# A change to a kernel

A Trainium2 kernel in Tile. Each change is traced through the code before it is run; then its result is given, and at the end why.

## The inputs

From the reference program:

~~~python
kernel_name = 'mk_sandwich_d2_jaxref_r8_bb7b89'
~~~

The reference program's inputs, by name, type and shape:

~~~text
L0_attn_hidden_states: float32 [4, 512, 256]
L0_attn_in_proj_w: float32 [4640, 256]
L0_attn_z_bias: float32 [256]
L0_attn_conv_w: float32 [4352, 4]
L0_attn_conv_b: float32 [4352]
L0_attn_D: float32 [32]
L0_attn_out_proj_w: float32 [256, 256]
L0_attn_norm1_w: float32 [256]
L0_attn_norm2_w: float32 [256]
L0_attn_gate_w: float32 [1024, 256]
L0_attn_up_w: float32 [1024, 256]
L0_attn_down_w: float32 [256, 1024]
L0_ffn_w_router: float32 [256, 8]
L0_ffn_w_fc: float32 [8, 256, 256]
L0_ffn_w_proj: float32 [8, 256, 256]
L1_attn_in_proj_w: float32 [512, 256]
L1_attn_gate_proj_w: float32 [512, 256]
L1_attn_out_proj_w: float32 [256, 512]
L1_attn_conv_weight: float32 [512, 4]
L1_attn_conv_bias: float32 [512]
L1_attn_dt_w: float32 [8, 64]
L1_attn_dt_b: float32 [8]
L1_attn_A_log: float32 [8, 64]
L1_attn_B: float32 [8, 64]
L1_attn_C: float32 [8, 64]
L1_attn_D: float32 [8, 64]
L1_ffn_gate: float32 [8, 256]
L1_ffn_expert_bias: float32 [8]
L1_ffn_w1: float32 [8, 128, 256]
L1_ffn_w2: float32 [8, 256, 128]
L1_ffn_w3: float32 [8, 128, 256]
L1_ffn_shared_w1: float32 [128, 256]
L1_ffn_shared_w2: float32 [256, 128]
L1_ffn_shared_w3: float32 [128, 256]
~~~

## The kernel

This version passes the check below. Parts that the changes do not touch are left out, as marked.

~~~python
from contextlib import ExitStack
import concourse.bass as bass
import concourse.tile as tile
from concourse import mybir
from concourse.masks import make_identity
from concourse._compat import with_exitstack
F32 = mybir.dt.float32
BF16 = mybir.dt.bfloat16
AF = mybir.ActivationFunctionType
ALU = mybir.AluOpType
AX = mybir.AxisListType
PSUM = bass.MemoryType.PSUM
B, L, DM = 4, 512, 256
P = 128
NC = L // P
NH = 32
NG = 8
EPS = 1e-5
COLS = [
    ("norm1", 2), ("norm2", 2), ("zb", 2), ("cw", 34 * 4), ("cb", 34), ("D0", 2),
    ("cw1", 16), ("cb1", 4), ("alog", 4), ("B1", 4), ("C1", 4), ("D1", 4),
]
# ... lines 23 to 26 left out
NCOL = _o
# ... lines 28 to 55 left out
):
    nc = tc.nc
    V, S, G, T = nc.vector, nc.scalar, nc.gpsimd, nc.tensor
    base = ctx.enter_context(tc.tile_pool(name="base", bufs=1))
    small = ctx.enter_context(tc.tile_pool(name="small", bufs=2))
    banks = [None]
    held = {"pj": 2, "df": 1, "cb": 1, "yA": 1, "yB": 1, "acc": 2, "a": 3, "b": 3}
    def ps(tag, n=1):
        bufs = held[tag]
        return banks[0].tile([P, n * 512], F32, tag=tag, name=f"ps_{tag}", bufs=bufs)
    xs = []
    for b in range(B):
        xt = base.tile([P, NC, DM], F32, tag=f"x{b}", name=f"x{b}")
        xs.append(xt)
    nc.sync.dma_start(out=xs[0], in_=x_in[0].rearrange("(c p) d -> p c d", p=P))
    col = base.tile([P, NCOL], F32, tag="col", name="col")
    nc.sync.dma_start(out=col, in_=cols)
    def cv(name, i=0):
        return col[:, OFF[name] + i : OFF[name] + i + 1]
    ident = base.tile([P, P], F32, tag="ident", name="ident")
    make_identity(nc, ident)
    nhalf = base.tile([P, NC], F32, tag="nhalf", name="nhalf")
    G.memset(nhalf, -0.5)
    rev = base.tile([P, 8], F32, tag="rev", name="rev")
    for i in range(8):
        G.memset(rev[:, i : i + 1], float(8 - i))
    def stats(src, s=""):
        st = small.tile([P, NC, 6], F32, tag="st" + s, name="st")
        mv = small.tile([P, NC, 2], F32, tag="mv" + s, name="mv")
        for c in range(NC):
            V.bn_stats(st[:, c, :], src[c] if isinstance(src, list) else src[:, c, :])
            V.bn_aggr(mv[:, c, :], st[:, c, :])
        return mv
    def rsqrt(src, tag):
        ve = small.tile([P, NC], F32, tag=tag + "e", name=tag + "e")
        V.tensor_scalar_add(ve, src, EPS)
        r = small.tile([P, NC], F32, tag=tag, name=tag)
        G.tensor_tensor(r, ve, nhalf, ALU.pow)
        return r
    def norm_to(dst, src, mv, r, c):
        V.tensor_scalar(dst, src, mv[:, c, 0:1], r[:, c : c + 1], ALU.subtract, ALU.mult)
    def transposed(dst, tiles, scale=None, bank="pj"):
        for k in range(2):
            p = ps(bank)
            for c in range(NC):
                T.transpose(p[:, c * P : (c + 1) * P], tiles[c][:, k * P : (k + 1) * P], ident)
            if scale is None:
                S.copy(dst[:, k, :], p)
            else:
                S.activation(dst[:, k, :], p, AF.Copy, scale=scale(k))
    def layernorm_T(xT, b, s):
        mv = stats(xs[b], s)
        r = rsqrt(mv[:, :, 1], "rs" + s)
        xn = h1s[b]
        for c in range(NC):
            norm_to(xn[:, c, :], xs[b][:, c, :], mv, r, c)
        transposed(xT, [xn[:, c, :] for c in range(NC)], None, s)
    taken = [None] * B
    def add_layernorm(b, parts, s, last=False):
        mv = stats(parts, s)
        r = rsqrt(mv[:, :, 1], "rs" + s)
        off = small.tile([P, NC], F32, tag=f"off{b}", name="off")
        V.tensor_tensor(off, mv[:, :, 0], r, ALU.mult)
        if taken[b] is not None:
            V.tensor_tensor(off, off, taken[b], ALU.add)
        taken[b] = off
        for c in range(NC):
            x = xs[b][:, c, :]
            V.scalar_tensor_tensor(x, parts[c], r[:, c : c + 1], x, ALU.mult, ALU.add)
            if last:
                V.tensor_scalar(x, x, off[:, c : c + 1], None, ALU.subtract)
    def quarters(banks2):
        return [banks2[c // 2][:, (c % 2) * DM : (c % 2 + 1) * DM] for c in range(NC)]
    def conv(dst, p, w, bias):
        S.activation(dst, p, AF.Identity, bias=bias, scale=w(3))
        for s in (1, 2, 3):
            V.scalar_tensor_tensor(dst[:, s:], p[:, : L - s], w(3 - s), dst[:, s:], ALU.mult, ALU.add)
    def log1p_exp(pool, z_ps, shape, tag, bias=None):
        e = pool.tile(shape, F32, tag=tag + "e", name=tag + "e", bufs=1)
# ... lines 135 to 138 left out
        S.activation(e, e, AF.Exp, scale=-1.0)
        u = pool.tile(shape, F32, tag=tag + "u", name=tag + "u", bufs=1)
# ... lines 141 to 145 left out
    def top1(l, pool, tag):
        shape = [P, NC, 8]
        m = pool.tile([P, NC], F32, tag=tag + "m", name=tag + "m")
        V.tensor_reduce(m, l, AX.X, ALU.max)
        r = pool.tile(shape, F32, tag=tag + "r", name=tag + "r")
        V.tensor_tensor(r, l, m.unsqueeze(2).to_broadcast(shape), ALU.is_equal)
        V.tensor_tensor(r, r, rev.unsqueeze(1).to_broadcast(shape), ALU.mult)
        q = pool.tile([P, NC], F32, tag=tag + "q", name=tag + "q")
        V.tensor_reduce(q, r, AX.X, ALU.max)
        V.tensor_tensor(r, r, q.unsqueeze(2).to_broadcast(shape), ALU.is_equal)
        return m, r
    def top2(l, pool):
        m1, o1 = top1(l, pool, "ta")
        l2 = pool.tile([P, NC, 8], F32, tag="tl", name="tl")
        V.scalar_tensor_tensor(l2, o1, -3e38, l, ALU.mult, ALU.add)
        m2, o2 = top1(l2, pool, "tb")
        return m1, o1, m2, o2
    def router(xT, w, bank):
        p = ps(bank)
        lg = p[:, : NC * 8].rearrange("p (c e) -> p c e", e=8)
        for c in range(NC):
            for k in range(2):
                T.matmul(lg[:, c, :], xT[:, k, c * P : (c + 1) * P], w[:, k, :], start=(k == 0), stop=(k == 1))
        return lg
    def weights_T(wt, bank):
        p = ps(bank)
        for c in range(NC):
            T.transpose(p[:8, c * P : (c + 1) * P], wt[:, c, :], ident)
        wT = wk.tile([8, L], F32, tag="wT" if bank == "a" else "sqe", name="wT", bufs=1)
        S.copy(wT, p[:8, :])
        return kept(wT, "wD" + bank)
    def kept(rows8, tag):
        d = dram.tile([8, L], F32, tag=tag, name=tag)
        nc.sync.dma_start(out=d, in_=rows8)
        return d
    def on_all(d, e, tag, bufs):
        t = wk.tile([P, L], F32, tag=tag, name=tag, bufs=bufs)
        nc.sync.dma_start(out=t, in_=d[e : e + 1, :].to_broadcast([P, L]))
        return t
    def rows(pt):
        return pt.rearrange("p (c d) -> p c d", d=DM)
    wst = ctx.enter_context(tc.tile_pool(name="wst", bufs=1))
    h1s = [base.tile([P, NC, DM], F32, tag=f"h{b}", name=f"h{b}") for b in range(B)]
    with ExitStack() as c1:
        w0 = c1.enter_context(tc.tile_pool(name="w0", bufs=1))
        wk = c1.enter_context(tc.tile_pool(name="wk0", bufs=1))
        banks[0] = c1.enter_context(tc.tile_pool(name="psum0", bufs=1, space=PSUM))
        win = w0.tile([P, 2, 4640], F32, tag="win", name="win")
        def load_win(a, z):
            nc.sync.dma_start(out=win[:, :, a:z], in_=w_in[:, :, a:z])
        load_win(0, 512)
        load_win(4608, 4640)
        for b in range(1, B):
            nc.scalar.dma_start(out=xs[b], in_=x_in[b].rearrange("(c p) d -> p c d", p=P))
        for g in range(NG):
            load_win(512 + g * 256, 768 + g * 256)
            load_win(2560 + g * 256, 2816 + g * 256)
        wo = w0.tile([P, 2, DM], F32, tag="wo", name="wo")
        nc.sync.dma_start(out=wo, in_=w_out)
        tri_u = w0.tile([P, P], F32, tag="tri_u", name="tri_u")
        G.memset(tri_u, 1.0)
        G.affine_select(out=tri_u, in_=tri_u, compare_op=ALU.is_ge, fill=0.0, base=0,
                        pattern=[[1, P]], channel_multiplier=-1)
        tri_s = w0.tile([P, P], F32, tag="tri_s", name="tri_s")
# ... lines 210 to 212 left out
        ones = w0.tile([P, P], F32, tag="ones", name="ones")
        G.memset(ones, 1.0)
        bdm = w0.tile([P, 4, 8], F32, tag="bdm", name="bdm")
# ... lines 216 to 219 left out
        pen = w0.tile([P, P], F32, tag="pen", name="pen")
        G.memset(pen, 1.0)
        part = w0.tile([P, 2], F32, tag="part", name="part")
# ... lines 223 to 234 left out
        named = w0.tile([P, 16], F32, tag="named", name="named")
# ... lines 236 to 241 left out
        for k in range(2):
            z = w0.tile([P, 8, P], BF16, tag=f"St{k}", name=f"St{k}")
# ... lines 244 to 246 left out
        alP = w0.tile([P, NC, P], F32, tag="alP", name="alP")
# ... lines 248 to 254 left out
        selE = w0.tile([P, 2, P], BF16, tag="selE", name="selE")
# ... lines 256 to 264 left out
        for k in range(2):
            z = w0.tile([P, NC, 4, 4, 32], F32, tag=f"xz{k}", name=f"xz{k}")
            G.memset(z, 0.0)
            xz.append(z)
        Hz = []
        for m in range(4):
            z = w0.tile([P, 3, 4, 32], F32, tag=f"Hz{m}", name=f"Hz{m}")
            G.memset(z, 0.0)
            Hz.append(z)
        eA = []
        for k in range(2):
            z = w0.tile([P, 4, 4, 8, 3], F32, tag=f"eA{k}", name=f"eA{k}")
            G.memset(z, 0.0)
            eA.append(z)
        def proj(uT, col0, n=P):
            p = ps("pj")
            for k in range(2):
                T.matmul(p[:n, :], win[:, k, col0 : col0 + n], uT[:, k, :], start=(k == 0), stop=(k == 1))
            return p
        class Batch:
            pass
        def second(t, k):
            for o in (0, 64):
                for i in range(3):
                    r0 = o + i * 16 + k * 8
                    for c in range(NC):
                        r = o + 48 + i * NC + c
                        nc.sync.dma_start(out=St[k][r : r + 1, :, :], in_=t.Mv[r0 : r0 + 8, c * P : (c + 1) * P])
            for c in (1, 2):
                G.tensor_copy(eA[k][:, :, :, :, c].rearrange("p m q d -> p q m d"),
                              t.ee[:, 2, c, k * 16 : (k + 1) * 16].rearrange("p (q m) -> p q m", m=4)
                              .unsqueeze(3).to_broadcast([P, 4, 4, 8]))
            p = proj(t.uT, 256 + k * P)
            xcT = wk.tile([P, L], F32, tag="xcT", name="xcT", bufs=3)
            conv(xcT, p, lambda i: cv("cw", k * 4 + i), cv("cb", k))
            t.xcT.append(xcT)
            yield
            p = ps("pj")
            for c in range(NC):
                T.transpose(p[:, c * P : (c + 1) * P], xcT[:, c * P : (c + 1) * P], ident)
            xd = wk.tile([P, 3, 16, 8], F32, tag="xd", name="xd", bufs=2)
            V.tensor_tensor(xd, p[:, : 3 * P].rearrange("p (c h e) -> p c h e", h=16, e=8),
                            t.ee[:, 1, 0:3, k * 16 : (k + 1) * 16].unsqueeze(3).to_broadcast([P, 3, 16, 8]), ALU.mult)
            t.xd.append(xd)
            for m in range(4):
                S.copy(xz[k][:, :, :, m, m * 8 : (m + 1) * 8].rearrange("p c q d -> p (c q) d"),
                       p.rearrange("p (a m d) -> p a m d", m=4, d=8)[:, :, m, :])
            yield
        def first(t):
# ... lines 314 to 316 left out
            q = small.tile([P, NC], F32, tag="q", name="q")
# ... lines 318 to 322 left out
            for c in range(NC):
                u = wk.tile([P, DM], F32, tag="u", name="u", bufs=4)
                norm_to(u, x[:, c, :], mv, r2, c)
                us.append(u)
            yield
            uT = wk.tile([P, 2, L], F32, tag="uT", name="uT", bufs=2)
            transposed(uT, us, lambda k: cv("norm1", k))
            t.uT = uT
            for c in range(NC):
                norm_to(h0[:, c, :], x[:, c, :], mv, r, c)
            yield
            p = ps("pj")
            for c in range(NC):
                for k in range(2):
                    T.matmul(p[:, c * NH : (c + 1) * NH], uT[:, k, c * P : (c + 1) * P], win[:, k, 4608:4640],
                             start=(k == 0), stop=(k == 1))
            dt = wk.tile([P, NC * NH], F32, tag="dt", name="dt", bufs=1)
            V.tensor_copy(dt, p[:, : NC * NH])
            yield
            l1p = log1p_exp(wk, dt, [P, NC * NH], "sp")
            al = wk.tile([P, NC, NH], F32, tag="al", name="al", bufs=1)
            alf = al.rearrange("p c h -> p (c h)")
# ... lines 345 to 351 left out
            yield
            t.zT = []
            for k in range(2):
                zT = wk.tile([P, L], F32, tag="zT", name="zT", bufs=3)
                S.activation(zT, proj(uT, k * P), AF.Silu, bias=cv("zb", k))
                t.zT.append(zT)
            yield
            p = ps("pj")
            for i, m in enumerate((tri_u, tri_s, ones)):
                T.matmul(p[:, i * P : (i + 1) * P], m, alf, start=True, stop=True)
            ee = wk.tile([P, 3, NC, NH], F32, tag="ee", name="ee", bufs=1)
            S.activation(ee.rearrange("p a c h -> p (a c h)"), p[:, : 3 * P], AF.Exp)
            t.ee = ee
            yield
            p = ps("pj")
            for c in range(NC):
                T.matmul(p[:, c * P : (c + 1) * P], alP[:, c, :], tri_u, start=True, stop=True)
            rest = wk.tile([P, L], F32, tag="rest", name="rest", bufs=1)
            hi = wk.tile([P, L], BF16, tag="hi", name="hi", bufs=2)
            V.tensor_copy(hi, p)
            V.scalar_tensor_tensor(rest, hi, part[:, 0:1], p, ALU.mult, ALU.add)
            hi = wk.tile([P, L], BF16, tag="hi", name="hi2", bufs=2)
            V.tensor_copy(hi, rest)
            Mv = wk.tile([P, L], BF16, tag="Mv", name="Mv", bufs=2)
# ... lines 376 to 379 left out
            for k in range(2):
                p = ps("pj")
                T.matmul(p, selE[:, k, :], Mv, start=True, stop=True)
                ebT = wk.tile([P, L], F32, tag="ebT", name="ebT", bufs=3)
                S.activation(ebT, p, AF.Exp)
                t.ebT.append(ebT)
                yield
            t.xcT, t.xd = [], []
            yield from second(t, 0)
        def load_pair(uT, pr):
            BT = wk.tile([P, L], F32, tag="BT", name="BT", bufs=4)
            m = 2 + pr
            conv(BT, proj(uT, 512 + pr * P), lambda t: cv("cw", m * 4 + t), cv("cb", m))
            CT = wk.tile([P, L], F32, tag="CT", name="CT", bufs=4)
            m2 = 18 + pr
            conv(CT, proj(uT, 2560 + pr * P), lambda t: cv("cw", m2 * 4 + t), cv("cb", m2))
            p = ps("pj")
            for c in range(3):
                T.transpose(p[:, c * P : (c + 1) * P], BT[:, c * P : (c + 1) * P], ident)
            bt = wk.tile([P, 3, P], F32, tag="bt", name="bt", bufs=3)
            S.copy(bt.rearrange("p c d -> p (c d)"), p[:, : 3 * P])
            return BT, CT, bt
        def scores(t, k, pair, BT, CT):
            df, cb = ps("df", 2), ps("cb", 2)
            for e in range(2):
                T.matmul(df[:, e * L : (e + 1) * L], St[k][e * 64 : e * 64 + 64, pair, :],
                         t.Mv[e * 64 : e * 64 + 64, :], start=True, stop=True)
            for c in range(NC):
                for e in range(2):
                    T.matmul(cb[:, e * L + c * P : e * L + (c + 1) * P],
                             BT[e * 64 : (e + 1) * 64, c * P : (c + 1) * P],
                             CT[e * 64 : (e + 1) * 64, c * P : (c + 1) * P], start=True, stop=True)
            sc = wk.tile([P, 2 * L], F32, tag="sc", name="sc", bufs=3)
            S.activation(sc, df, AF.Exp)
            V.tensor_tensor(sc, sc, cb, ALU.mult)
            scv = sc.rearrange("p (a i) -> p a i", i=P)
            G.affine_select(out=scv, in_=scv, compare_op=ALU.is_ge, fill=0.0, base=0,
                            pattern=[[0, 2 * NC], [1, P]], channel_multiplier=-1)
            return sc
        def states(t, k, m, pairs):
            p = ps("pj")
            for c in range(3):
                for i in range(2):
                    T.matmul(p[:, i * 48 : (i + 1) * 48].rearrange("p (e d c) -> p c e d", d=8, c=3)[:, c],
                             pairs[i][2][:, c, :],
                             t.xd[k][:, c].rearrange("p (i e m) d -> p i e m d", e=2, m=4)[:, i, :, m, :],
                             start=True, stop=True)
            H = wk.tile([P, 4, 8, 3], F32, tag="H", name="H", bufs=2)
            V.tensor_tensor_scan(H.rearrange("p q d c -> p (q d c)"),
                                 eA[k][:, m].rearrange("p q d c -> p (q d c)"), p[:, :96], 0.0, ALU.mult, ALU.add)
            V.tensor_tensor(Hz[m][:, :, :, m * 8 : (m + 1) * 8], H.rearrange("p q d c -> p c q d"),
                            bdm.unsqueeze(1).to_broadcast([P, 3, 4, 8]), ALU.mult)
        def batch(b):
            t = Batch()
            t.b = b
            return t
        t = batch(0)
        for _ in first(t):
            pass
        nxt = [load_pair(t.uT, 0), load_pair(t.uT, 1)]
        order = [(k, m) for k in range(2) for m in range(4)]
        for b in range(B):
            ahead = batch(b + 1) if b + 1 < B else None
            aside = second(t, 1)
            for g, (k, m) in enumerate(order):
                cur = nxt
                if m == 0:
                    yA, yB = ps("yA"), ps("yB")
                scs = [scores(t, k, i * 4 + m, cur[i][0], cur[i][1]) for i in range(2)]
                states(t, k, m, cur)
                next(aside, None)
                if g == 3:
                    for _ in aside:
                        pass
                if g + 1 < NG:
                    nxt = [load_pair(t.uT, 2 * g + 2), load_pair(t.uT, 2 * g + 3)]
                elif ahead:
                    for _ in aside:
                        pass
                    nxt = [load_pair(ahead.uT, 0), load_pair(ahead.uT, 1)]
                for c in range(NC):
                    for q in range(4):
                        T.matmul(yA[q * 32 : (q + 1) * 32, c * P : (c + 1) * P], xz[k][:, c, q, m, :],
                                 scs[q // 2][:, (q % 2) * L + c * P : (q % 2) * L + (c + 1) * P],
                                 start=(m == 0 and c == 0), stop=(m == 3 and c == 3), skip_group_check=True)
                for c in range(1, NC):
                    for q in range(4):
                        T.matmul(yB[q * 32 : (q + 1) * 32, c * P : (c + 1) * P], Hz[m][:, c - 1, q, :],
                                 cur[q // 2][1][:, c * P : (c + 1) * P],
                                 start=(m == 0 and c == 1), stop=(m == 3 and c == 3), skip_group_check=True)
                if m == 3:
                    gT, ebT = t.xcT[k], t.ebT[k]
                    V.scalar_tensor_tensor(gT, gT, cv("D0", k), yA, ALU.mult, ALU.add)
                    V.tensor_tensor(ebT[:, P:], ebT[:, P:], yB[:, P:], ALU.mult)
                    G.tensor_tensor(gT[:, P:], gT[:, P:], ebT[:, P:], ALU.add)
                    G.tensor_tensor(gT, gT, t.zT[k], ALU.mult)
                if g >= 3 and ahead:
                    if g == 3:
                        aside = first(ahead)
                    for _ in range(2):
                        next(aside, None)
            h0 = h1s[b]
            for c2 in range(2):
                p = ps("pj")
                for i in range(2):
                    c = c2 * 2 + i
                    for k in range(2):
                        T.matmul(p[:, i * DM : (i + 1) * DM], t.xcT[k][:, c * P : (c + 1) * P], wo[:, k, :],
                                 start=(k == 0), stop=(k == 1))
                V.tensor_tensor(h0[:, c2 * 2 : c2 * 2 + 2, :], h0[:, c2 * 2 : c2 * 2 + 2, :], rows(p), ALU.add)
            t = ahead
    w2 = ctx.enter_context(tc.tile_pool(name="w2", bufs=1))
    wk = ctx.enter_context(tc.tile_pool(name="wk2", bufs=1))
    dram = ctx.enter_context(tc.tile_pool(name="dram", bufs=2, space=bass.MemoryType.DRAM))
    banks[0] = ctx.enter_context(tc.tile_pool(name="psum", bufs=1, space=PSUM))
    def weight(src, tag, dt=F32):
        t = w2.tile(list(src.shape), dt, tag=tag, name=tag)
        (nc.sync if dt == F32 else nc.gpsimd).dma_start(out=t, in_=src)
        return t
    An = w2.tile([P, 4], F32, tag="An", name="An")
    S.activation(An, col[:, OFF["alog"] : OFF["alog"] + 4], AF.Exp)
    V.tensor_scalar_mul(An, An, -1.0)
    BC = w2.tile([P, 4], F32, tag="BC", name="BC")
    V.tensor_tensor(BC, col[:, OFF["B1"] : OFF["B1"] + 4], col[:, OFF["C1"] : OFF["C1"] + 4], ALU.mult)
    def before_ff(b, got):
        h1 = h1s[b]
        mv = stats(h1, "a")
        q = small.tile([P, NC], F32, tag="q", name="q")
        V.tensor_tensor(q, mv[:, :, 0], mv[:, :, 0], ALU.mult)
        V.tensor_tensor(q, q, mv[:, :, 1], ALU.add)
        r = rsqrt(q, "rsa")
        v = wk.tile([P, NC, DM], F32, tag="v", name="v", bufs=1)
        for c in range(NC):
            V.tensor_scalar_mul(v[:, c, :], h1[:, c, :], r[:, c : c + 1])
        yield 1.0
        vT = wk.tile([P, 2, L], F32, tag="xTa", name="vT", bufs=3)
        transposed(vT, [v[:, c, :] for c in range(NC)], lambda k: cv("norm2", k), "a")
        got.append(vT)
        yield 1.0
    def feed_forward(b, got):
        h1, vT = h1s[b], got[0]
        acc = [ps("acc"), ps("acc")]
        pend = []
        for f in range(9):
            if f < 8:
                we = wst.tile([P, 8, P], F32, tag="we", name="wf", bufs=3)
                nc.sync.dma_start(out=we[:, 0:2, :], in_=w_gate[:, :, f * P : (f + 1) * P])
                nc.sync.dma_start(out=we[:, 2:4, :], in_=w_up[:, :, f * P : (f + 1) * P])
                nc.sync.dma_start(out=we[:, 4:6, :].rearrange("p a c -> p (a c)"), in_=w_down[:, f, :])
                gp, up = ps("a"), ps("a")
                for i, p in enumerate((gp, up)):
                    for k in range(2):
                        T.matmul(p, we[:, i * 2 + k, :], vT[:, k, :], start=(k == 0), stop=(k == 1))
                sg = wk.tile([P, L], F32, tag="s2a", name="sg", bufs=2)
                S.activation(sg, gp, AF.Silu)
                hT = wk.tile([P, L], F32, tag="ha", name="hT", bufs=3)
                V.tensor_tensor(hT, sg, up, ALU.mult)
                pend.append((f, hT, we))
                yield 3.4
            if f > 0:
                i, h, wp = pend.pop(0)
                for c in range(NC):
                    T.matmul(acc[c // 2][:, (c % 2) * DM : (c % 2 + 1) * DM], h[:, c * P : (c + 1) * P],
                             wp[:, 4:6, :].rearrange("p a c -> p (a c)"), start=(i == 0 and c % 2 == 0),
                             stop=(i == 7 and c % 2 == 1), skip_group_check=True)
                yield 1.7
        for c2 in range(2):
            V.tensor_tensor(h1[:, c2 * 2 : c2 * 2 + 2, :], h1[:, c2 * 2 : c2 * 2 + 2, :], rows(acc[c2]), ALU.add)
        add_layernorm(b, [h1[:, c, :] for c in range(NC)], "a")
        yield 1.0
    def route0(b, got):
        xT = wk.tile([P, 2, L], F32, tag="xTa", name="xT0", bufs=3)
        layernorm_T(xT, b, "a")
        yield 1.0
        lg = small.tile([P, NC, 8], F32, tag="lg", name="lg")
        V.tensor_copy(lg, router(xT, wr, "a"))
        m1, o1, m2, o2 = top2(lg, small)
        V.tensor_tensor(m2, m2, m1, ALU.subtract)
        e = small.tile([P, NC], F32, tag="e", name="e")
        S.activation(e, m2, AF.Exp)
        p1 = small.tile([P, NC], F32, tag="p1", name="p1")
        V.tensor_scalar_add(p1, e, 1.0)
        V.reciprocal(p1, p1)
        V.tensor_tensor(e, e, p1, ALU.mult)
        shape = [P, NC, 8]
        V.tensor_tensor(o1, o1, p1.unsqueeze(2).to_broadcast(shape), ALU.mult)
        V.tensor_tensor(o2, o2, e.unsqueeze(2).to_broadcast(shape), ALU.mult)
        V.tensor_tensor(o1, o1, o2, ALU.add)
        yield 1.0
        got.append((xT, weights_T(o1, "a")))
        yield 1.0
    def experts0(b, got):
        xT, wT = got[0]
        acc = [ps("acc"), ps("acc")]
        pend = []
        def flush(n):
            while len(pend) > n:
                i, h, wp = pend.pop(0)
                for c in range(NC):
                    T.matmul(acc[c // 2][:, (c % 2) * DM : (c % 2 + 1) * DM], h[:, c * P : (c + 1) * P],
                             wp[:, 2 + i % 2, :], start=(i == 0 and c % 2 == 0), stop=(i == 15 and c % 2 == 1),
                             skip_group_check=True)
        for e in range(8):
            we = wst.tile([P, 4, DM], F32, tag="we", name="we", bufs=3)
# ... lines 584 to 586 left out
            for d in range(2):
# ... lines 588 to 590 left out
                rl = wk.tile([P, L], F32, tag="s2a", name="rl", bufs=2)
                S.activation(rl, p, AF.Relu)
                h = wk.tile([P, L], F32, tag="ha", name="h", bufs=3)
# ... lines 594 to 600 left out
        for c2 in range(2):
# ... lines 602 to 604 left out
    def mixer1(b):
        xT = wk.tile([P, 2, L], F32, tag="xTb", name="xT1", bufs=2)
        layernorm_T(xT, b, "b")
        yield 1.0
        X = wk.tile([P, 4, L], F32, tag="q8", name="X", bufs=2)
        for m in range(4):
            p = ps("b")
            for k in range(2):
                T.matmul(p, w1i[:, k, m * P : (m + 1) * P], xT[:, k, :], start=(k == 0), stop=(k == 1))
            cx = wk.tile([P, L], F32, tag="s2b", name="cx", bufs=2)
            conv(cx, p, lambda t, m=m: cv("cw1", m * 4 + t), cv("cb1", m))
            S.activation(X[:, m, :], cx, AF.Silu)
            yield 1.7
        Gt = wk.tile([P, 4, L], F32, tag="q8", name="Gt", bufs=2)
        for m in range(4):
            p = ps("b")
            for k in range(2):
                T.matmul(p, w1g[:, k, m * P : (m + 1) * P], xT[:, k, :], start=(k == 0), stop=(k == 1))
            S.activation(Gt[:, m, :], p, AF.Sigmoid)
            yield 1.7
        dp = ps("b")
        for m in range(4):
            T.matmul(dp[:8, :], dtw[:, m, :], X[:, m, :], start=(m == 0), stop=(m == 3))
        yield 3.4
        dts = log1p_exp(wk, dp[:8, :], [8, L], "sq", bias=dtb)
        rel = wk.tile([8, L], F32, tag="sqe", name="rel", bufs=1)
        V.tensor_scalar(rel, dp[:8, :], dtb, 0.0, ALU.add, ALU.max)
        V.tensor_tensor(dts, dts, rel, ALU.add)
        dD = kept(dts, "dD")
        for m in range(4):
            a = wk.tile([P, L], F32, tag="db", name="db", bufs=2)
            for i in range(2):
                nc.sync.dma_start(out=a[i * 64 : (i + 1) * 64, :],
                                  in_=dD[2 * m + i : 2 * m + i + 1, :].to_broadcast([64, L]))
            u = wk.tile([P, L], F32, tag="hb", name="uu", bufs=4)
            V.scalar_tensor_tensor(u, a, BC[:, m : m + 1], X[:, m, :], ALU.mult, ALU.mult)
            S.activation(a, a, AF.Exp, scale=An[:, m : m + 1])
            s = wk.tile([P, L], F32, tag="hb", name="ss", bufs=4)
            V.tensor_tensor_scan(s, a, u, 0.0, ALU.mult, ALU.add)
            V.scalar_tensor_tensor(s, X[:, m, :], cv("D1", m), s, ALU.mult, ALU.add)
            V.tensor_tensor(Gt[:, m, :], s, Gt[:, m, :], ALU.mult)
            yield 0.9
        outs = []
        for c2 in range(2):
            p = ps("b")
            for i in range(2):
                c = c2 * 2 + i
                for m in range(4):
                    T.matmul(p[:, i * DM : (i + 1) * DM], Gt[:, m, c * P : (c + 1) * P], w1o[:, m, :],
                             start=(m == 0), stop=(m == 3))
            outs.append(p)
            yield 3.4
        add_layernorm(b, quarters(outs), "b")
        yield 1.0
    def experts1(b):
        xT = wk.tile([P, 2, L], F32, tag="xTb", name="xT2", bufs=2)
        layernorm_T(xT, b, "b")
        yield 1.0
        sc = small.tile([P, NC, 8], F32, tag="lg1", name="sg")
        S.activation(sc, router(xT, fg, "b"), AF.Sigmoid)
        sel = small.tile([P, NC, 8], F32, tag="sel", name="sel")
        V.tensor_tensor(sel, sc, fb.unsqueeze(1).to_broadcast([P, NC, 8]), ALU.add)
        _, o1, _, o2 = top2(sel, small)
        V.tensor_tensor(o1, o1, o2, ALU.add)
        V.tensor_tensor(o1, o1, sc, ALU.mult)
        yield 1.0
        def gated(dst, w1, w3, rhs):
            gp, up = ps("b"), ps("b")
            for p, w in ((gp, w1), (up, w3)):
                for k in range(2):
                    T.matmul(p, w[:, k, :], rhs[:, k, :], start=(k == 0), stop=(k == 1))
            sg = wk.tile([P, L], F32, tag="s2b", name="sg", bufs=2)
            S.activation(sg, gp, AF.Silu)
            V.tensor_tensor(dst, sg, up, ALU.mult)
        hs = wk.tile([P, L], F32, tag="hs", name="hs", bufs=1)
        gated(hs, sw1, sw3, xT)
        yield 3.4
        wT = weights_T(o1, "b")
        he = wk.tile([P, 8, L], BF16, tag="he", name="he", bufs=1)
        for e in range(8):
            wb = on_all(wT, e, "wbb", 3)
            xb = wk.tile([P, 2, L], BF16, tag="xb", name="xb", bufs=2)
            V.tensor_tensor(xb, xT, wb.unsqueeze(1).to_broadcast([P, 2, L]), ALU.mult)
            gated(he[:, e, :], fw1[:, e, :, :], fw3[:, e, :, :], xb)
            yield 1.8
        outs = []
        for c2 in range(2):
            p = ps("b")
            for i in range(2):
                c = c2 * 2 + i
                o = p[:, i * DM : (i + 1) * DM]
                T.matmul(o, hs[:, c * P : (c + 1) * P], sw2, start=True, stop=False)
                for e in range(8):
                    T.matmul(o, he[:, e, c * P : (c + 1) * P], fw2[:, e, :], start=False, stop=(e == 7))
            outs.append(p)
            yield 2.6
        add_layernorm(b, quarters(outs), "b", last=True)
        nc.sync.dma_start(out=out[b].rearrange("(c p) d -> p c d", p=P), in_=xs[b])
        yield 0.0
    def together(*lanes):
        live = [[0.0, n, total, iter(gens)] for n, (total, gens) in enumerate(lanes)]
        def one_by_one(gens):
            for g in gens:
                yield from g()
        for l in live:
            l[3] = one_by_one(l[3])
        while live:
            live.sort(key=lambda l: (l[0], l[1]))
            l = live[0]
            step = next(l[3], None)
            if step is None:
                live.pop(0)
            else:
                l[0] += step / l[2]
    got, gotf = [[] for _ in range(B)], [[] for _ in range(B)]
    FF, R0, E0, M1, E1 = 46.0, 3.0, 62.0, 25.0, 28.0
    def fb0(b):
        return lambda: before_ff(b, gotf[b])
    def ff(b):
        return lambda: feed_forward(b, gotf[b])
    def r0(b):
        return lambda: route0(b, got[b])
    def e0(b):
        return lambda: experts0(b, got[b])
    def m1(b):
        return lambda: mixer1(b)
    def e1(b):
        return lambda: experts1(b)
    together((1.0, [fb0(0)]))
    together((FF, [ff(0)]), (FF / 2, [fb0(1)]))
# ... lines 735 to 748 left out
    together((FF, [ff(1)]), (FF / 2, [r0(0)]))
    together((E0 + FF, [e0(0), ff(2)]), (E0 / 4, [fb0(2), r0(1)]))
    together((E0 + FF, [e0(1), ff(3)]), (E0 / 4, [fb0(3), r0(2)]), (M1 + E1, [m1(0), e1(0)]))
    together((E0, [e0(2)]), (E0 / 4, [r0(3)]), (M1, [m1(1)]))
    together((E0, [e0(3)]), (M1, [m1(2)]))
    together((M1, [m1(3)]), (2 * E1, [e1(1), e1(2)]))
    together((E1, [e1(3)]))
def _arranged(i):
    import numpy as np
    def f(n):
        return np.asarray(i[n])
    def kt(w, k):
        return np.ascontiguousarray(w.reshape(k, P, -1).transpose(1, 0, 2))
    def cols(v):
        return v.reshape(-1, P).T
    a, z = "L0_attn_", "L1_attn_"
    o = np.arange(2048).reshape(2, 2, 2, 4, 64).transpose(0, 3, 1, 2, 4).reshape(-1)
    o = np.concatenate([np.arange(256), 256 + o, 2304 + o])
    w_in = f(a + "in_proj_w")
    w_in = np.concatenate([w_in[:256], w_in[256:4608][o], w_in[4608:]])
# ... lines 769 to 817 left out
def kernel(**inputs):
# ... lines 819 to 825 left out
    for name, a in _arranged(inputs).items():
        a = _np.ascontiguousarray(a)
        arrays[f"in_{name}_dram"] = a
        args.append(nc.dram_tensor(f"in_{name}_dram", a.shape, _mybir.dt.from_np(a.dtype), kind="ExternalInput").ap())
    o = nc.dram_tensor("out_0_dram", (B, L, DM), _mybir.dt.float32, kind="ExternalOutput").ap()
# ... lines 831 to 835 left out
~~~

## The check

Each version is built for the chip and then run in the instruction-level simulator with its race detector on. The run must end, and the outputs must be finite and agree with the reference within bounds. A version can fail by a data race, a semaphore race, a deadlock, NaN or inf, wrong values, a read of memory that it has not written, or a refusal by the build. The simulator fills memory that was never written with NaN and refuses most reads of bytes that still belong to an earlier tile. Tile gives a tile its slot at its first write; tiles of one tag take their slots in the order in which the code first writes them, while other ready work may be reordered; a deadlock over slots is found when the kernel is built. The race detector takes semaphore waits and drains, with what follows from them, as order. Queue order serves between TensorE's matmuls and transposes, except in the row-tile case below; on another engine it does not order a compute instruction's write after an earlier compute instruction's read, whatever the distance. It also counts as data races, when nothing orders them, two engines on one PSUM bank and 32-partition quadrant, reads included; two matmuls from different row tiles of one tiling mode into one bank and quadrant; and two Pool instructions in which different Q7 cores both read or both write the same 16 partitions, the cores being counted from each operand's start partition. A wait on an engine's compute instruction covers its earlier compute instructions. Most reads of SBUF or PSUM bytes last written under another tensor's name are refused, padding included.

## Change 1, to the kernel above

~~~diff
--- before.py
+++ after.py
@@ -59,7 +59,7 @@
     base = ctx.enter_context(tc.tile_pool(name="base", bufs=1))
     small = ctx.enter_context(tc.tile_pool(name="small", bufs=2))
     banks = [None]
-    held = {"pj": 2, "df": 1, "cb": 1, "yA": 1, "yB": 1, "acc": 2, "a": 3, "b": 3}
+    held = {"pj": 2, "dc": 1, "yA": 1, "yB": 1, "acc": 2, "a": 2, "b": 4}
     def ps(tag, n=1):
         bufs = held[tag]
         return banks[0].tile([P, n * 512], F32, tag=tag, name=f"ps_{tag}", bufs=bufs)
@@ -186,20 +186,79 @@
         return pt.rearrange("p (c d) -> p c d", d=DM)
     wst = ctx.enter_context(tc.tile_pool(name="wst", bufs=1))
     h1s = [base.tile([P, NC, DM], F32, tag=f"h{b}", name=f"h{b}") for b in range(B)]
+    def before_ff(b, got):
+        h1 = h1s[b]
+        mv = stats(h1, "a")
+        q = small.tile([P, NC], F32, tag="q", name="q")
+        V.tensor_tensor(q, mv[:, :, 0], mv[:, :, 0], ALU.mult)
+        V.tensor_tensor(q, q, mv[:, :, 1], ALU.add)
+        r = rsqrt(q, "rsa")
+        v = wk.tile([P, NC, DM], F32, tag="v", name="v", bufs=1)
+        for c in range(NC):
+            V.tensor_scalar_mul(v[:, c, :], h1[:, c, :], r[:, c : c + 1])
+        yield 1.0
+        vT = wk.tile([P, 2, L], F32, tag="vT", name="vT", bufs=1)
+        transposed(vT, [v[:, c, :] for c in range(NC)], lambda k: cv("norm2", k), "a")
+        got.append(vT)
+        yield 1.0
+    def feed_forward(b, got):
+        h1, vT = h1s[b], got[0]
+        for half in range(2):
+            hs, wds = [], []
+            for f in range(half * 4, half * 4 + 4):
+                we = wst.tile([P, 4, P], F32, tag="wf", name="wf", bufs=2)
+                nc.sync.dma_start(out=we[:, 0:2, :], in_=w_gate[:, :, f * P : (f + 1) * P])
+                nc.sync.dma_start(out=we[:, 2:4, :], in_=w_up[:, :, f * P : (f + 1) * P])
+                wd = wst.tile([P, DM], F32, tag="wd", name="wd", bufs=5)
+                nc.sync.dma_start(out=wd, in_=w_down[:, f, :])
+                gp, up = ps("a"), ps("a")
+                for k in range(2):
+                    T.matmul(gp, we[:, k, :], vT[:, k, :], start=(k == 0), stop=(k == 1))
+                th = wk.tile([P, L], F32, tag="th", name="th", bufs=2)
+                S.activation(th, gp, AF.Tanh, scale=0.5)
+                V.scalar_tensor_tensor(th, th, 1.0, gp, ALU.add, ALU.mult)
+                yield 1.7
+                for k in range(2):
+                    T.matmul(up, we[:, 2 + k, :], vT[:, k, :], start=(k == 0), stop=(k == 1))
+                hT = wk.tile([P, L], F32, tag="hT", name="hT", bufs=5)
+                V.scalar_tensor_tensor(hT, th, 0.5, up, ALU.mult, ALU.mult)
+                hs.append(hT)
+                wds.append(wd)
+                yield 1.7
+            for c2 in range(2):
+                acc = ps("a")
+                for i in range(2):
+                    c = c2 * 2 + i
+                    for f in range(4):
+                        T.matmul(acc[:, i * DM : (i + 1) * DM], hs[f][:, c * P : (c + 1) * P], wds[f],
+                                 start=(f == 0), stop=(f == 3))
+                    if i == 0:
+                        yield 1.7
+                h = h1[:, c2 * 2 : c2 * 2 + 2, :]
+                V.tensor_tensor(h, h, rows(acc), ALU.add)
+                yield 1.7
+        add_layernorm(b, [h1[:, c, :] for c in range(NC)], "a")
+        yield 1.0
+    def ff_lane(b):
+        got = []
+        yield from before_ff(b, got)
+        yield from feed_forward(b, got)
     with ExitStack() as c1:
         w0 = c1.enter_context(tc.tile_pool(name="w0", bufs=1))
         wk = c1.enter_context(tc.tile_pool(name="wk0", bufs=1))
         banks[0] = c1.enter_context(tc.tile_pool(name="psum0", bufs=1, space=PSUM))
-        win = w0.tile([P, 2, 4640], F32, tag="win", name="win")
-        def load_win(a, z):
-            nc.sync.dma_start(out=win[:, :, a:z], in_=w_in[:, :, a:z])
-        load_win(0, 512)
-        load_win(4608, 4640)
+        win = w0.tile([P, 2, 544], F32, tag="win", name="win")
+        nc.sync.dma_start(out=win[:, :, :512], in_=w_in[:, :, :512])
+        nc.sync.dma_start(out=win[:, :, 512:], in_=w_in[:, :, 4608:])
         for b in range(1, B):
             nc.scalar.dma_start(out=xs[b], in_=x_in[b].rearrange("(c p) d -> p c d", p=P))
-        for g in range(NG):
-            load_win(512 + g * 256, 768 + g * 256)
-            load_win(2560 + g * 256, 2816 + g * 256)
+        def load_group(g):
+            t = w0.tile([P, 2, 2, 2 * P], F32, tag="wg", name="wg", bufs=3)
+            for i in range(2):
+                o = 512 + i * 2048 + g * 256
+                nc.sync.dma_start(out=t[:, i], in_=w_in[:, :, o : o + 256])
+            return t
+        wgs = [load_group(0), load_group(1)]
         wo = w0.tile([P, 2, DM], F32, tag="wo", name="wo")
         nc.sync.dma_start(out=wo, in_=w_out)
         tri_u = w0.tile([P, P], F32, tag="tri_u", name="tri_u")
@@ -276,10 +335,10 @@
             z = w0.tile([P, 4, 4, 8, 3], F32, tag=f"eA{k}", name=f"eA{k}")
             G.memset(z, 0.0)
             eA.append(z)
-        def proj(uT, col0, n=P):
+        def proj(uT, w):
             p = ps("pj")
             for k in range(2):
-                T.matmul(p[:n, :], win[:, k, col0 : col0 + n], uT[:, k, :], start=(k == 0), stop=(k == 1))
+                T.matmul(p, w[:, k, :], uT[:, k, :], start=(k == 0), stop=(k == 1))
             return p
         class Batch:
             pass
@@ -294,7 +353,7 @@
                 G.tensor_copy(eA[k][:, :, :, :, c].rearrange("p m q d -> p q m d"),
                               t.ee[:, 2, c, k * 16 : (k + 1) * 16].rearrange("p (q m) -> p q m", m=4)
                               .unsqueeze(3).to_broadcast([P, 4, 4, 8]))
-            p = proj(t.uT, 256 + k * P)
+            p = proj(t.uT, win[:, :, 256 + k * P : 256 + (k + 1) * P])
             xcT = wk.tile([P, L], F32, tag="xcT", name="xcT", bufs=3)
             conv(xcT, p, lambda i: cv("cw", k * 4 + i), cv("cb", k))
             t.xcT.append(xcT)
@@ -334,7 +393,7 @@
             p = ps("pj")
             for c in range(NC):
                 for k in range(2):
-                    T.matmul(p[:, c * NH : (c + 1) * NH], uT[:, k, c * P : (c + 1) * P], win[:, k, 4608:4640],
+                    T.matmul(p[:, c * NH : (c + 1) * NH], uT[:, k, c * P : (c + 1) * P], win[:, k, 512:544],
                              start=(k == 0), stop=(k == 1))
             dt = wk.tile([P, NC * NH], F32, tag="dt", name="dt", bufs=1)
             V.tensor_copy(dt, p[:, : NC * NH])
@@ -353,7 +412,7 @@
             t.zT = []
             for k in range(2):
                 zT = wk.tile([P, L], F32, tag="zT", name="zT", bufs=3)
-                S.activation(zT, proj(uT, k * P), AF.Silu, bias=cv("zb", k))
+                S.activation(zT, proj(uT, win[:, :, k * P : (k + 1) * P]), AF.Silu, bias=cv("zb", k))
                 t.zT.append(zT)
             yield
             p = ps("pj")
@@ -386,42 +445,48 @@
                 yield
             t.xcT, t.xd = [], []
             yield from second(t, 0)
-        def load_pair(uT, pr):
-            BT = wk.tile([P, L], F32, tag="BT", name="BT", bufs=4)
-            m = 2 + pr
-            conv(BT, proj(uT, 512 + pr * P), lambda t: cv("cw", m * 4 + t), cv("cb", m))
-            CT = wk.tile([P, L], F32, tag="CT", name="CT", bufs=4)
-            m2 = 18 + pr
-            conv(CT, proj(uT, 2560 + pr * P), lambda t: cv("cw", m2 * 4 + t), cv("cb", m2))
+        class Pair:
+            pass
+        def load_pair(uT, wg, pr, pair):
+            for i, tag in enumerate(("BT", "CT")):
+                t = wk.tile([P, L], F32, tag=tag, name=tag, bufs=4)
+                m = 2 + i * 16 + pr
+                j = pr % 2
+                conv(t, proj(uT, wg[:, i, :, j * P : (j + 1) * P]), lambda t, m=m: cv("cw", m * 4 + t), cv("cb", m))
+                setattr(pair, tag, t)
+                yield
             p = ps("pj")
             for c in range(3):
-                T.transpose(p[:, c * P : (c + 1) * P], BT[:, c * P : (c + 1) * P], ident)
-            bt = wk.tile([P, 3, P], F32, tag="bt", name="bt", bufs=3)
-            S.copy(bt.rearrange("p c d -> p (c d)"), p[:, : 3 * P])
-            return BT, CT, bt
-        def scores(t, k, pair, BT, CT):
-            df, cb = ps("df", 2), ps("cb", 2)
+                T.transpose(p[:, c * P : (c + 1) * P], pair.BT[:, c * P : (c + 1) * P], ident)
+            pair.bt = wk.tile([P, 3, P], F32, tag="bt", name="bt", bufs=3)
+            S.copy(pair.bt.rearrange("p c d -> p (c d)"), p[:, : 3 * P])
+            yield
+        def scores(t, k, pair, of, scs):
+            df = ps("dc", 2)
             for e in range(2):
                 T.matmul(df[:, e * L : (e + 1) * L], St[k][e * 64 : e * 64 + 64, pair, :],
                          t.Mv[e * 64 : e * 64 + 64, :], start=True, stop=True)
+            sc = wk.tile([P, 2 * L], F32, tag="sc", name="sc", bufs=3)
+            S.activation(sc, df, AF.Exp)
+            yield
+            cb = ps("dc", 2)
             for c in range(NC):
                 for e in range(2):
                     T.matmul(cb[:, e * L + c * P : e * L + (c + 1) * P],
-                             BT[e * 64 : (e + 1) * 64, c * P : (c + 1) * P],
-                             CT[e * 64 : (e + 1) * 64, c * P : (c + 1) * P], start=True, stop=True)
-            sc = wk.tile([P, 2 * L], F32, tag="sc", name="sc", bufs=3)
-            S.activation(sc, df, AF.Exp)
+                             of.BT[e * 64 : (e + 1) * 64, c * P : (c + 1) * P],
+                             of.CT[e * 64 : (e + 1) * 64, c * P : (c + 1) * P], start=True, stop=True)
             V.tensor_tensor(sc, sc, cb, ALU.mult)
             scv = sc.rearrange("p (a i) -> p a i", i=P)
             G.affine_select(out=scv, in_=scv, compare_op=ALU.is_ge, fill=0.0, base=0,
                             pattern=[[0, 2 * NC], [1, P]], channel_multiplier=-1)
-            return sc
+            scs.append(sc)
+            yield
         def states(t, k, m, pairs):
             p = ps("pj")
             for c in range(3):
                 for i in range(2):
                     T.matmul(p[:, i * 48 : (i + 1) * 48].rearrange("p (e d c) -> p c e d", d=8, c=3)[:, c],
-                             pairs[i][2][:, c, :],
+                             pairs[i].bt[:, c, :],
                              t.xd[k][:, c].rearrange("p (i e m) d -> p i e m d", e=2, m=4)[:, i, :, m, :],
                              start=True, stop=True)
             H = wk.tile([P, 4, 8, 3], F32, tag="H", name="H", bufs=2)
@@ -436,27 +501,45 @@
         t = batch(0)
         for _ in first(t):
             pass
-        nxt = [load_pair(t.uT, 0), load_pair(t.uT, 1)]
         order = [(k, m) for k in range(2) for m in range(4)]
+        nxt = [Pair(), Pair()]
+        for i in range(2):
+            for _ in load_pair(t.uT, wgs[0], i, nxt[i]):
+                pass
+        wgs.pop(0)
         for b in range(B):
             ahead = batch(b + 1) if b + 1 < B else None
             aside = second(t, 1)
+            side = ff_lane(b - 1) if b > 0 else iter(())
             for g, (k, m) in enumerate(order):
                 cur = nxt
                 if m == 0:
                     yA, yB = ps("yA"), ps("yB")
-                scs = [scores(t, k, i * 4 + m, cur[i][0], cur[i][1]) for i in range(2)]
+                if g == NG - 1:
+                    for _ in aside:
+                        pass
+                of = t if g + 1 < NG else ahead
+                nxt = [Pair(), Pair()]
+                loads = [iter(()), iter(())]
+                if of:
+                    wg = wgs.pop(0)
+                    if ahead or g + 2 < NG:
+                        wgs.append(load_group((g + 2) % NG))
+                    loads = [load_pair(of.uT, wg, (2 * g + 2) % (2 * NG) + i, nxt[i]) for i in range(2)]
+                scs = []
+                parts = [scores(t, k, i * 4 + m, cur[i], scs) for i in range(2)]
+                for i in range(2):
+                    for gen in (parts[i], loads[i], parts[i], loads[i], side):
+                        next(gen, None)
+                    if i == 0:
+                        next(loads[0], None)
                 states(t, k, m, cur)
                 next(aside, None)
+                next(loads[1], None)
                 if g == 3:
                     for _ in aside:
                         pass
-                if g + 1 < NG:
-                    nxt = [load_pair(t.uT, 2 * g + 2), load_pair(t.uT, 2 * g + 3)]
-                elif ahead:
-                    for _ in aside:
-                        pass
-                    nxt = [load_pair(ahead.uT, 0), load_pair(ahead.uT, 1)]
+                next(side, None)
                 for c in range(NC):
                     for q in range(4):
                         T.matmul(yA[q * 32 : (q + 1) * 32, c * P : (c + 1) * P], xz[k][:, c, q, m, :],
@@ -465,7 +548,7 @@
                 for c in range(1, NC):
                     for q in range(4):
                         T.matmul(yB[q * 32 : (q + 1) * 32, c * P : (c + 1) * P], Hz[m][:, c - 1, q, :],
-                                 cur[q // 2][1][:, c * P : (c + 1) * P],
+                                 cur[q // 2].CT[:, c * P : (c + 1) * P],
                                  start=(m == 0 and c == 1), stop=(m == 3 and c == 3), skip_group_check=True)
                 if m == 3:
                     gT, ebT = t.xcT[k], t.ebT[k]
@@ -473,11 +556,14 @@
                     V.tensor_tensor(ebT[:, P:], ebT[:, P:], yB[:, P:], ALU.mult)
                     G.tensor_tensor(gT[:, P:], gT[:, P:], ebT[:, P:], ALU.add)
                     G.tensor_tensor(gT, gT, t.zT[k], ALU.mult)
+                next(side, None)
                 if g >= 3 and ahead:
                     if g == 3:
                         aside = first(ahead)
                     for _ in range(2):
                         next(aside, None)
+            for _ in side:
+                pass
             h0 = h1s[b]
             for c2 in range(2):
                 p = ps("pj")
@@ -501,54 +587,8 @@
     V.tensor_scalar_mul(An, An, -1.0)
     BC = w2.tile([P, 4], F32, tag="BC", name="BC")
     V.tensor_tensor(BC, col[:, OFF["B1"] : OFF["B1"] + 4], col[:, OFF["C1"] : OFF["C1"] + 4], ALU.mult)
-    def before_ff(b, got):
-        h1 = h1s[b]
-        mv = stats(h1, "a")
-        q = small.tile([P, NC], F32, tag="q", name="q")
-        V.tensor_tensor(q, mv[:, :, 0], mv[:, :, 0], ALU.mult)
-        V.tensor_tensor(q, q, mv[:, :, 1], ALU.add)
-        r = rsqrt(q, "rsa")
-        v = wk.tile([P, NC, DM], F32, tag="v", name="v", bufs=1)
-        for c in range(NC):
-            V.tensor_scalar_mul(v[:, c, :], h1[:, c, :], r[:, c : c + 1])
-        yield 1.0
-        vT = wk.tile([P, 2, L], F32, tag="xTa", name="vT", bufs=3)
-        transposed(vT, [v[:, c, :] for c in range(NC)], lambda k: cv("norm2", k), "a")
-        got.append(vT)
-        yield 1.0
-    def feed_forward(b, got):
-        h1, vT = h1s[b], got[0]
-        acc = [ps("acc"), ps("acc")]
-        pend = []
-        for f in range(9):
-            if f < 8:
-                we = wst.tile([P, 8, P], F32, tag="we", name="wf", bufs=3)
-                nc.sync.dma_start(out=we[:, 0:2, :], in_=w_gate[:, :, f * P : (f + 1) * P])
-                nc.sync.dma_start(out=we[:, 2:4, :], in_=w_up[:, :, f * P : (f + 1) * P])
-                nc.sync.dma_start(out=we[:, 4:6, :].rearrange("p a c -> p (a c)"), in_=w_down[:, f, :])
-                gp, up = ps("a"), ps("a")
-                for i, p in enumerate((gp, up)):
-                    for k in range(2):
-                        T.matmul(p, we[:, i * 2 + k, :], vT[:, k, :], start=(k == 0), stop=(k == 1))
-                sg = wk.tile([P, L], F32, tag="s2a", name="sg", bufs=2)
-                S.activation(sg, gp, AF.Silu)
-                hT = wk.tile([P, L], F32, tag="ha", name="hT", bufs=3)
-                V.tensor_tensor(hT, sg, up, ALU.mult)
-                pend.append((f, hT, we))
-                yield 3.4
-            if f > 0:
-                i, h, wp = pend.pop(0)
-                for c in range(NC):
-                    T.matmul(acc[c // 2][:, (c % 2) * DM : (c % 2 + 1) * DM], h[:, c * P : (c + 1) * P],
-                             wp[:, 4:6, :].rearrange("p a c -> p (a c)"), start=(i == 0 and c % 2 == 0),
-                             stop=(i == 7 and c % 2 == 1), skip_group_check=True)
-                yield 1.7
-        for c2 in range(2):
-            V.tensor_tensor(h1[:, c2 * 2 : c2 * 2 + 2, :], h1[:, c2 * 2 : c2 * 2 + 2, :], rows(acc[c2]), ALU.add)
-        add_layernorm(b, [h1[:, c, :] for c in range(NC)], "a")
-        yield 1.0
     def route0(b, got):
-        xT = wk.tile([P, 2, L], F32, tag="xTa", name="xT0", bufs=3)
+        xT = wk.tile([P, 2, L], F32, tag="xTa", name="xT0", bufs=2)
         layernorm_T(xT, b, "a")
         yield 1.0
         lg = small.tile([P, NC, 8], F32, tag="lg", name="lg")
@@ -716,12 +756,10 @@
                 live.pop(0)
             else:
                 l[0] += step / l[2]
-    got, gotf = [[] for _ in range(B)], [[] for _ in range(B)]
+    got = [[] for _ in range(B)]
     FF, R0, E0, M1, E1 = 46.0, 3.0, 62.0, 25.0, 28.0
-    def fb0(b):
-        return lambda: before_ff(b, gotf[b])
     def ff(b):
-        return lambda: feed_forward(b, gotf[b])
+        return lambda: ff_lane(b)
     def r0(b):
         return lambda: route0(b, got[b])
     def e0(b):
@@ -730,8 +768,6 @@
         return lambda: mixer1(b)
     def e1(b):
         return lambda: experts1(b)
-    together((1.0, [fb0(0)]))
-    together((FF, [ff(0)]), (FF / 2, [fb0(1)]))
     wr = weight(w_router, "wr")
     w1i = weight(w1_in, "w1i")
     w1g = weight(w1_gate, "w1g")
@@ -746,13 +782,13 @@
     sw1 = weight(s_w1, "sw1")
     sw3 = weight(s_w3, "sw3")
     sw2 = weight(s_w2, "sw2")
-    together((FF, [ff(1)]), (FF / 2, [r0(0)]))
-    together((E0 + FF, [e0(0), ff(2)]), (E0 / 4, [fb0(2), r0(1)]))
-    together((E0 + FF, [e0(1), ff(3)]), (E0 / 4, [fb0(3), r0(2)]), (M1 + E1, [m1(0), e1(0)]))
+    together((FF, [ff(3)]), (R0, [r0(0)]))
+    together((E0, [e0(0)]), (E0 / 4, [r0(1)]))
+    together((E0, [e0(1)]), (E0 / 4, [r0(2)]), (M1, [m1(0)]))
     together((E0, [e0(2)]), (E0 / 4, [r0(3)]), (M1, [m1(1)]))
     together((E0, [e0(3)]), (M1, [m1(2)]))
-    together((M1, [m1(3)]), (2 * E1, [e1(1), e1(2)]))
-    together((E1, [e1(3)]))
+    together((M1, [m1(3)]), (2 * E1, [e1(0), e1(1)]))
+    together((E1, [e1(2)]), (E1, [e1(3)]))
 def _arranged(i):
     import numpy as np
     def f(n):
~~~

### Trace

1. Hunks in order.
- `held`: `df` and `cb` merge into `dc` (1 buf, 2 banks); `a` 3→2, `b` 3→4.
- `before_ff` and `feed_forward` move ahead of phase 1, with the new `ff_lane` and new tags `vT`(1), `wf`(2), `wd`(5), `th`(2), `hT`(5). `acc` now comes from tag `a`. Silu is built from Tanh.
- `win` shrinks to 544 columns; `load_group` streams `wg` (3 bufs).
- `proj` takes a weight view; callers are re-indexed.
- `load_pair` and `scores` become generators; `df` and `cb` share `dc`.
- The main loop interleaves `parts`, `loads`, `side`, `aside`.
- The old feed-forward is removed; `xTa` 3→2.
- The `together` schedule changes; `e1(2)` and `e1(3)` run side by side.

2. Do the PSUM banks fit? Phase 1: pj 2 + dc 2 + yA 1 + yB 1 + a 2 = 8. Phase 2: acc 2 + a 2 + b 4 = 8. The Trainium skill, "PSUM — Partial Sum Buffer", gives 8 banks per partition. Both totals fit exactly.

3. Does SBUF fit? Phase 1, per partition: `win` drops from 37120 to 4352 bytes (−32768). Added: `wg` 3×4096 = 12288, `v` 4096, `vT` 4096, `th` 4096, `hT` 10240, `wf` 4096, `wd` 5120, total 44032. Net growth is 11264 bytes. Phase 2 adds `vT` 4096, `th` 4096, `hT` 10240, `wf` 4096, `wd` 5120 = 27648 and loses one `xTa` slot (−4096), net 23552. Tag `we` keeps its size, since `[P, 4, DM]` is also 4096 bytes.
Printed phase 2 tiles, in KiB: base 32.9; wst 21; wk2: v 4, vT 4, th 4, hT 10, xTa 8, wT 2, s2a 4, ha 6, xTb 8, q8 16, s2b 4, sqe 2, squ 2, db 4, hb 8, hs 2, he 8, wbb 6, xb 4 = 106; small about 3. That is about 163 before w2 and one broadcast tag of `experts0`. The shapes in w2 come from `_arranged`, which is partly left out, so the total against about 208 KiB cannot be formed. The risk stays open.

4. Names. `before_ff` reads `wk`, which is rebound in the enclosing function: `wk0` in phase 1, `wk2` for `ff(3)`. `ps` reads `banks[0]` at call time. `load_pair` rebinds a local `t`, and `lambda t, m=m` shadows it harmlessly. `first` is partly left out; its printed `proj` calls are all converted.

5. Weight groups. `wgs` = [0, 1]; group 0 is popped after the prologue. At b=0, g=0: pop group 1, append group 2, `pr` = 2, 3. At g=6: pop 7, append (8 % 8) = 0, `pr` = 14, 15. At g=7: pop 0, append 1, `pr` = 0, 1 for `ahead`. At b=3, g=5: pop 6, append 7; g=6: pop 7, no append; g=7: `of` is None. Columns: `512 + g*256 + j*128` equals `512 + pr*128`; for i=1 the base is 2560 and `m` = 18+pr. `t[:, i]` is [P, 2, 256], matching the source slice. The third slot's previous owner was last read one step earlier, so the DMA wait is satisfiable.

6. Generator counts. `loads[0]` gets two `next` calls in the tuple and one under `if i == 0`: BT, CT, bt. `loads[1]` gets two, then one after `states`. `parts[i]` gets two, so `scs` holds both entries before the `yA` matmuls.
- `bt`, 3 slots: two `cur`, then `nxt[0].bt`; `nxt[1].bt` is written after `states` has read both `cur`. Closed.
- `BT` and `CT`, 4 slots: two `cur` and two `nxt`.
- At g=7, `aside` is drained before `load_pair(of.uT, ...)` evaluates `ahead.uT`. The drain now precedes `scores` at g=7. `second(ahead, 0)` rewrites `St[0]`, `eA[0]`, `xz[0]`, while g=7 uses k=1. `xd` (2 slots) takes the slot of `t.xd[0]`, last read at g=3. `Mv` has 2 slots; `ee` was written before g=7 already (six advances over g=3..6 plus three more).

7. Slot `dc`. `df` is written, read by `S.activation(sc, df, AF.Exp)`, then released; `cb` takes the slot and is read by `V.tensor_tensor(sc, sc, cb, ...)`. Row tile e=0 writes the first bank and e=1 the second, in both. Could a new `df` from rows 0–63 collide with the earlier `cb`? The new tile waits for the release of the old one, which follows the reader, which waited on the matmuls. Ordered by semaphores.

8. Feed-forward in phase 1. Yields: 2 + 2×(8+4) + 1 = 27; `next(side)` is called 4×8 = 32 times, then drained. `h1s[b-1]` received its `wo` sum at the end of batch b−1. Tag `a`, first writes in order: two transposes, gp0, up0, gp1, up1, …, acc0, acc1. gp1 needs gp0 released; both its readers were traced before. `hT` and `wd`: four held and five slots; half 1, f=4 takes the fifth, f=5 waits on the acc matmuls traced earlier. `th` reads one PSUM input, `gp`, after `th` is written, so ScalarE and VectorE do not overlap on the bank.
Values: (tanh(g/2)+1)·g = 2·silu(g); ×0.5×up gives silu·up. In `acc`, i=1 starts after i=0 stopped; the start clears bits, not data. `vT` is fixed before `h1` is changed.
Shared small tags: `q` in `first` and `before_ff` is read by the next lines in `before_ff`; `rsa` is consumed before any yield. `off{b}` has 2 slots and is chained as before. `add_layernorm(b-1)` updates `xs[b-1]`, whose phase 1 readers are done.

9. `together((FF, [ff(3)]), (R0, [r0(0)]))` shares `a` with 2 slots. Order: ff step (1/46), r0 step 1 (two transposes, both copied out; 1/3), then ff runs until past 0.333 = 15.3 units. Ff units: 2 after setup, then 1.7 each; eight steps give 15.6, ending after up3. r0 step 2 (router, copied at once) runs with nothing held. Next bound is 0.667 = 30.7: four acc steps reach 22.4, five more reach 30.9, ending after gp6 with its readers traced. `weights_T` takes a slot before up6 is first written; no cycle forms.

10. `xTa` with 2 slots: `e0(b)` holds one and `r0(b+1)` writes the other; `r0(b+2)` starts after `e0(b)` is fully traced. `experts0` is partly left out; its printed lines consume `p` directly with Relu. r0(3) follows ff(3).

11. `e1(2)` beside `e1(3)`, alternating steps, lane 0 first.
- `xTb` has 2 slots, one each.
- `o1` is `tar` from `small`, bufs 2, one each.
- `hs` has `bufs=1`. Lane 0 step 3 writes `hs(2)` in `gated(hs, sw1, sw3, xT)`. Lane 1 step 3 then writes `hs(3)`, which needs `hs(2)` released. `hs(2)` is read by `T.matmul(o, hs[...], sw2, ...)` in lane 0's output stage, into a `ps("b")` tile.
- Tag `b` is first written in code order. Lane 1 step 3 holds gp and up; `up` is released only by `V.tensor_tensor(dst, sg, up)`, blocked on `hs`. Three slots still cycle. Lane 0 step 4: `weights_T`, then gated e=0 writes `he(2)`. Lane 1 step 4: gated e=0 writes `he(3)`, `bufs=1`, blocked until lane 0's output matmuls; its `up` is stuck as well. Lane 0 e=1 completes with two slots. Lane 1 e=1: `up` is stuck, three held. Lane 0 e=2: gp takes the last slot, Silu needs an `s2b` slot. `s2b` has 2 slots, held by lane 1's `sg` of step 3 and step 4, both unread.
- Correction: `s2b` blocks earlier. After lane 1 step 4 both slots are held, so lane 0 e=1 cannot write `sg`. `he(2)` is never finished, lane 0's output matmuls never run, and `hs(2)` and `he(2)` are never released.
The earlier `together((M1, [m1(3)]), (2 * E1, [e1(0), e1(1)]))` runs the two `e1` in sequence, so it has no such cycle.

12. Weighing. The slot cycle over `hs`, `he` and `s2b` in the last `together` holds on every schedule, since same-tag tiles are first written in code order. The open competitor is SBUF space in phase 2, which would refuse the build, but the total cannot be formed from the printed lines. The forecast is a deadlock found at build.

Verdict before the run: it deadlocks (chance of passing: 3 in 100).

### Result

The version deadlocked.

~~~text
DeadlockException: Deadlock detected!
Tile hs_8504 (needed by I-8513, InstTensorTensor from kernel.py::718) is waiting for a slot of tag 'hs' (without tag= or offset=, a tile's tag is its name) of pool 'wk2' (bufs=1); all of that tag's slots are held by hs_8494.
Tile he_8546 (needed by I-8559, InstTensorTensor from kernel.py::718) is waiting for a slot of tag 'he' (without tag= or offset=, a tile's tag is its name) of pool 'wk2' (bufs=1); all of that tag's slots are held by he_8523.
Tile sg_8570 (needed by I-8571, InstActivation from kernel.py::717) is waiting for a slot of tag 's2b' of pool 'wk2' (bufs=2); all of that tag's slots are held by sg_8511, sg_8557.
Tile ps_b_8577 (needed by I-8579, InstMatmult from kernel.py::715) is waiting for a slot of tag 'b' of pool 'psum' (bufs=4); all of that tag's slots are held by ps_b_8506, ps_b_8552, ps_b_8564, ps_b_8565.
Tile xb_8601 (needed by I-8602, InstTensorTensor from kernel.py::727) is waiting for a slot of tag 'xb' (without tag= or offset=, a tile's tag is its name) of pool 'wk2' (bufs=2); all of that tag's slots are held by xb_8575, xb_8588.
Tile wbb_8638 (needed by I-8639, InstDMACopy from kernel.py::183) is waiting for a slot of tag 'wbb' (without tag= or offset=, a tile's tag is its name) of pool 'wk2' (bufs=3); all of that tag's slots are held by wbb_8599, wbb_8612, wbb_8625.
If the tiles on a line above must be live at the same time, raise bufs= for their tag or give some of them another tag.
  line 867, in kernel: with _tile.TileContext(nc) as tc:
~~~

## Trying a fix

Step 11 found this: `hs_8504` and `he_8546` are batch 3's tiles, held out by batch 2's `hs_8494` and `he_8523`, and `sg_8511` and `sg_8557` fill `s2b`. The last `together` must trace `e1(2)` to its end before `e1(3)`; larger `bufs` would need SBUF space of unknown size.

~~~diff
--- before.py
+++ after.py
@@ -789,5 +789,5 @@
     together((E0, [e0(3)]), (M1, [m1(2)]))
     together((M1, [m1(3)]), (2 * E1, [e1(0), e1(1)]))
-    together((E1, [e1(2)]), (E1, [e1(3)]))
+    together((2 * E1, [e1(2), e1(3)]))
 def _arranged(i):
     import numpy as np
~~~

One lane runs `e1(2)` to its output matmuls before `e1(3)` first writes `hs` and `he`, so each single slot can be released, as with `e1(0)` and `e1(1)`. No tile or byte is added, and the message lists no tile of an earlier stage. What remains is a hidden fault: the phase 2 space total is open, and races and values in the interleaved phase 1 have not yet been run. A pass is likely. Chance of passing: 85 in 100.

The patched version passed the check.

The run confirms that a single lane removes the slot cycle. It cures the fault but adds more order than needed: `e1(2)` and `e1(3)` lose the alternation the change gave them. "must trace" is too strong: a second slot for both `hs` and `he` is another place to mend. "space of unknown size" is false: it takes 2048 + 8192 bytes per partition; only the free room was unknown.

## Why change 1 failed

The deciding rule is Tile's. As the check states, tiles of one tag are first written in code order; besides that, a slot is freed only after its holder's last use. Before the change the `bufs=1` lines were protected by the schedule: runs of `experts1` followed one another and never alternated.

On a chip. The build stops while the instructions are being ordered, so no program exists and nothing reaches a chip.

The trace in hindsight. The forecast was right, by the right cause: step 11 decided it, and its correction names the cycle. Its first pass was false: "Lane 0 e=1 completes with two slots"; that expert's Silu is the blocked one, as the correction says. What the first pass then says of lane 1's e=1 and lane 0's e=2 falls with it: tag `b` is already full before either gets a slot.

Step 6 is false in "six advances over g=3..6 plus three more": two at g=3 and three each at g=4, 5, 6 give eleven. Step 5 is false in "last read one step earlier": with three slots, the group loaded at step g can take the slot of the group read at step g−2. Step 3 miscounts `base`: the printed tiles give 16384 + 16384 + 856 + 512 + 16 + 32 = 34184 bytes, 33.4 KiB and not 32.9. None of these slips changes its step's conclusion.

Step 3's open SBUF doubt is settled: the patched version adds no tile and no byte, and it passes, so phase 2 fits. That pass also supports the conclusions of steps 2 and 4 to 10 in the simulator. Steps 3, 4 and 10 rested on left-out lines of `_arranged`, `first` and `experts0`.

To carry over. When a schedule change interleaves two runs of one generator, list each tag whose tile stays live across a `yield` and count the slots that the concurrent runs hold of it together. Where there are fewer slots than that, show that the holder's last use needs nothing that the waiting run holds. A blocked first write also pins the inputs it would have read, which can starve the other run.
